# A change to a kernel

A Trainium2 kernel in raw Bass. Each change is traced through the code before it is run; then its result is given, and at the end why.

## The inputs

From the reference program:

~~~python
kernel_name = 'mk_flamingo_gated_d1_seqx_r4_356c52'
~~~

The reference program's inputs, by name, type and shape:

~~~text
x: float32 [32, 128, 512]
ctx_2048: float32 [32, 128, 512]
g_xattn: float32 [1]
g_ffn: float32 [1]
L0_xattn_q_w: float32 [512, 512]
L0_xattn_q_b: float32 [512]
L0_xattn_k_w: float32 [512, 512]
L0_xattn_k_b: float32 [512]
L0_xattn_v_w: float32 [512, 512]
L0_xattn_v_b: float32 [512]
L0_xattn_k_img_w: float32 [512, 512]
L0_xattn_k_img_b: float32 [512]
L0_xattn_v_img_w: float32 [512, 512]
L0_xattn_v_img_b: float32 [512]
L0_xattn_o_w: float32 [512, 512]
L0_xattn_o_b: float32 [512]
L0_xattn_norm_q_w: float32 [512]
L0_xattn_norm_k_w: float32 [512]
L0_xattn_norm_k_img_w: float32 [512]
L0_ffn_W_fc: float32 [2048, 512]
L0_ffn_W_proj: float32 [512, 2048]
~~~

## The kernel

This version passes the check below. Parts that the changes do not touch are left out, as marked.

~~~python
from contextlib import ExitStack
import concourse.bass as bass
from concourse import mybir
F32 = mybir.dt.float32
F16 = mybir.dt.float16
BF16 = mybir.dt.bfloat16
ALU = mybir.AluOpType
ACT = mybir.ActivationFunctionType
AX = mybir.AxisListType
RMAX = bass.bass_isa.ReduceOp.max
P = 128
LN_EPS = 1e-5
QK_EPS = 1e-6
FFN_EPS = 2.0 ** -23
TINY = 1e-30
GROUP = 64
TERNARY_CLIP = 1.001171767711639404296875e-08
X_SCALE = 2.0 ** 10
W_MAX = 2.0 ** 10
W_SUM = 2.0 ** 15
C_MAX = 2.0 ** 14
QK_SCALE = 2.0 ** 10
V_SCALE = 2.0 ** -18
LOG_P_SCALE = 9.70406052783923
R_MAX = 181.0
def gated_cross_attention_kernel(nc, x, ctx_t, gains, wq_t, wk_t, wv_t, wo_t, q_b, k_b, o_b, norm_q, norm_k, v_b,
                                 w_fc_t, w_proj_t, out):
    NT = x.shape[0]
    D = x.shape[2]
    C = D // P
    HID = w_fc_t.shape[2]
    M = HID // P
    HD = 32
    H = D // HD
    J = 4
    NG = NT // J
    R = 2 * P
    UP = 4
    LAG = 4
    NU = HID * D // (P * 512)
    TERN = 8
    PLACES = ((0, 2, 1, 1, 1, 1, 1, 1), (1,) * 8, (1,) * 8, (1, 1, 1, 1, 1, 1, 2, 0))
    TD = 5
    TABS = 6
    TAHEAD = 4
    assert C == 4 and M == 4 * UP and H == 16 and NT % J == 0 and J * TERN == 2 * NU
    stack = ExitStack()
    with stack:
        def sb(name, shape, dt=F32):
            return stack.enter_context(nc.sbuf_tensor(name, shape, dt))
        def sem(name):
            return stack.enter_context(nc.semaphore(name))
        def sems(name, n):
            return [sem(f"{name}{i}") for i in range(n)]
        banks = [stack.enter_context(nc.psum_tensor(f"bank{i}", [P, 512], F32)) for i in range(8)]
        score_ps = banks[0:4]
        q_ps, k_ps, v_ps, o_ps = score_ps
        up_ps = banks[4]
        mix_ps = banks[5]
        tr_a, tr_b = banks[6:8]
        ident = sb("ident", [P, P])
        ident_b = sb("ident_b", [P, P], BF16)
        ones_col = sb("ones_col", [P, 1])
        minus_half = sb("minus_half", [P, 2])
        group_mean = sb("group_mean", [P, P], BF16)
        gain_in = sb("gain_in", [P, 2])
        gain = sb("gain", [P, 2])
        w_hi = [sb(f"w{n}_hi", [P, C, D], F16) for n in "qkvo"]
        w_lo = [sb(f"w{n}_lo", [P, C, D], F16) for n in "qkvo"]
        w_top = sb("w_top", [P, 4])
        w_top_all = sb("w_top_all", [P, 4])
        w_step = sb("w_step", [P, 4])
        w_scale = sb("w_scale", [P, 4])
        w1 = sb("w1", [P, C, HID], BF16)
        w2 = sb("w2", [P, M, D], BF16)
        qb_sb = sb("qb_sb", [P, D])
        kb_sb = sb("kb_sb", [P, D])
        qk_norm = sb("qk_norm", [P, D])
        o_const = sb("o_const", [P, D])
# ... lines 80 to 86 left out
        o_unscale0 = sb("o_unscale0", [P, 1])
        scale_top = sb("scale_top", [P, NU])
        fc_top = sb("fc_top", [P, 1])
        fc_top_all = sb("fc_top_all", [P, 1])
# ... lines 91 to 176 left out
        gain_ready, vb_ready, wov_done, setup_dve = (sem(n) for n in ("gain_ready", "vb_ready", "wov_done", "setup_dve"))
        abs_ready, sign_ready, gsum_done, tscale_ready, tmask_ready, tsigned_ready, tern_ready = (
            sem(n) for n in ("abs_ready", "sign_ready", "gsum_done", "tscale_ready", "tmask_ready",
                             "tsigned_ready", "tern_ready"))
        fc_top_part, fc_top_spread, fc_top_ready, ffn_consts = (
            sem(n) for n in ("fc_top_part", "fc_top_spread", "fc_top_ready", "ffn_consts"))
# ... lines 183 to 202 left out
        pinv_ready, attn_ready, at_done, ahi_ready, alo_ready = (
            sem(n) for n in ("pinv_ready", "attn_ready", "at_done", "ahi_ready", "alo_ready"))
# ... lines 205 to 213 left out
        def need(eng, s, n):
            if not isinstance(n, int) or n > 0:
                eng.wait_ge(s, n)
        def held(eng, n):
            if not isinstance(n, int):
                eng.compute_val(n)
            return n
        def piece(t, f):
            return UP * t - 2 * UP + f
        def pairs_before(g, j):
            return 2 * g + j // 2 - 1
        def last_slot(t):
            return isinstance(t, int) and t == NT - 1
        def units(t, place, tern):
            before = TERN * t + sum(PLACES[t][:place]) if tern else 0
            return range(before, before + PLACES[t][place]) if tern else ()
        def ternary_bank(n):
            if n < NU:
                return up_ps
            return mix_ps if n % TERN < sum(PLACES[n // TERN][:5]) else o_ps
        def ternary_place(n):
            if n < NU:
                return w1[:, n // 4, (n % 4) * 512:(n % 4 + 1) * 512]
            return w2[:, n - NU, :]
        def ternary_stage(b):
            return (b, 2) if b < 4 else (2 + b % 2, 3 + (b - 4) // 2)
        @block.sync
        def _(sp):
            def load_tile(t, b):
                need(sp, xb_ready, t - 3)
                sp.dma_start(x_sb[b][:, :], x[bass.ds(t, 1), :, :]).then_inc(x_in[b], 16)
                need(sp, clo_ready, t - 1)
                sp.dma_start(ctx_sb[b % 2][:, :], ctx_t[bass.ds(t, 1), :, :]).then_inc(ctx_in[b % 2], 16)
            def load_ternary(b):
                if b < 4:
                    sp.wait_ge(w_lo_ready[b], 1)
                    if b == 3:
                        sp.wait_ge(wov_done, 1)
                else:
                    sp.wait_ge(sign_ready, 4 * (b - 2) + 4)
                s = ternary_stage(b)[0]
                src = w_fc_t[:, b, :] if b < 4 else w_proj_t[:, (b - 4) * 4:(b - 3) * 4, :]
                sp.dma_start(stage[s], src).then_inc(stage_in[s], 16)
            def store(t, i):
                sp.wait_ge(out_ready, t + 1)
                sp.dma_start(out[bass.ds(t, 1), :, :], out_sb[i % 2][:, :]).then_inc(out_free[i % 2], 16)
# ... lines 260 to 281 left out
            def round_of(g):
                for j in range(J):
                    t = J * g + j
                    if not isinstance(t, int) or t + 3 < NT:
                        load_tile(t + 3, (j + 3) % 4)
                    store(t - LAG, j)
# ... lines 288 to 295 left out
        def _(pe):
            def transpose4(dst, src, done):
                for c in range(C):
                    last = nc.tensor.transpose(dst[:, c * P:(c + 1) * P], src[:, c * P:(c + 1) * P], ident[:, :])
                last.then_inc(done, 1)
            def project(dst, hi, lo, w, done):
                for c in range(C):
                    col = slice(c * P, (c + 1) * P)
                    nc.tensor.matmul(dst[:, :], hi[:, col], w_hi[w][:, c, :], start=(c == 0), stop=False)
                    nc.tensor.matmul(dst[:, :], hi[:, col], w_lo[w][:, c, :], start=False, stop=False)
                    last = nc.tensor.matmul(dst[:, :], lo[:, col], w_hi[w][:, c, :], start=False, stop=(c == C - 1))
                last.then_inc(done, 1)
            def project_first(dst, hi, hi_ready, lo, lo_ready, w, done):
                pe.wait_ge(w_hi_ready, w + 1)
                for n, (rows, ready, weight) in enumerate(((hi, hi_ready, w_hi[w]), (lo, lo_ready, w_hi[w]),
                                                           (hi, w_lo_ready[w], w_lo[w]))):
                    pe.wait_ge(ready, 1)
                    for c in range(C):
                        last = nc.tensor.matmul(dst[:, :], rows[:, c * P:(c + 1) * P], weight[:, c, :],
                                                start=(n == 0 and c == 0), stop=(n == 2 and c == C - 1))
                last.then_inc(done, 1)
            def spread(dst, column, done, eye=ident):
                nc.tensor.matmul(dst[:, 0:P], column.to_broadcast([P, P]), eye[:, :], start=True, stop=True).then_inc(done, 1)
            def ffn_up(g, j, f, dst, banks=1):
                t, i, n = J * g + j, (j // 2 + 1) % 2, UP * (j % 2) + f
                if n == 0:
                    pe.wait_ge(flo_ready, t)
                    need(pe, hms_ready, pairs_before(g, j))
                need(pe, relu_ready, piece(t, f) - banks + 1)
                for u in range(2):
                    m = 2 * n + u
                    half = slice(u * R, (u + 1) * R)
                    for c in range(C):
                        w = w1[:, c, m * P:(m + 1) * P]
                        nc.tensor.matmul(dst[:, half], w, ft_hi[i][:, c, :], start=(c == 0), stop=False)
                        last = nc.tensor.matmul(dst[:, half], w, ft_lo[i][:, c, :], start=False, stop=(c == C - 1))
                last.then_inc(up_done, 1)
            def ffn_down(g, j, p, dst, waits=1):
                i, sums = j // 2, j % 2 == 0 and p == (3 if waits == 4 else 1)
                if j % 2 == 0 and (p == 0 or waits == 4):
                    n = 2 * (3 - p) if waits == 4 else 0
                    pe.wait_ge(hlo_ready, piece(J * g + j, 0) - n)
                if sums:
                    pe.wait_ge(hsum_ready, 2 * UP * pairs_before(g, j))
                    pe.wait_ge(relu_ready, piece(J * g + j, 0))
                for m in range(4 * p, 4 * p + 4):
                    row = slice(m * R + j % 2 * P, m * R + j % 2 * P + P)
                    nc.tensor.matmul(dst[:, :], ht_hi[i][:, row], w2[:, m, :], start=(m == 0), stop=False)
                    last = nc.tensor.matmul(dst[:, :], ht_lo[i][:, row], w2[:, m, :], start=False, stop=(m == M - 1))
                    if p == 3 and m == M - 1:
                        last.then_inc(down_done, 1)
                    if sums and m % 2:
                        square_sum(m % 4 // 2).then_inc(hss_done, 1)
            def square_sum(i):
                return nc.tensor.matmul(up_ps[:, i:i + 1], hh_sum[:, i * P:(i + 1) * P], ones_col[:, :], start=True, stop=True)
            def ternary(n):
                pe.wait_ge(abs_ready, n + 1)
                need(pe, tscale_ready, n)
                if ternary_bank(n) is o_ps:
                    pe.wait_ge(exp_ready, 4 * (n // TERN) + 4)
                nc.tensor.matmul(ternary_bank(n)[:, :], group_mean[:, :], abs_w[n % TABS], start=True, stop=True).then_inc(gsum_done, 1)
            def normed_rows(t, dst):
                pe.wait_ge(x1n_ready, t + 1)
                transpose4(dst, x1n, ft_done)
            def values_of(t, b):
                pe.wait_ge(plo_ready, 4 * t + b + 1)
                for u in range(4):
                    h = slice((4 * u + b) * HD, (4 * u + b + 1) * HD)
                    q = slice(u * P, (u + 1) * P)
                    nc.tensor.matmul(mix_ps[:, h], pt_hi[b % 2][:, q], v_hi[:, h], start=True, stop=False)
                    nc.tensor.matmul(mix_ps[:, h], pt_hi[b % 2][:, q], v_lo[:, h], start=False, stop=False)
                    last = nc.tensor.matmul(mix_ps[:, h], pt_lo[b % 2][:, q], v_hi[:, h], start=False, stop=True)
                last.then_inc(pv_done, 1)
            def probs_t(t, b):
                pe.wait_ge(exp_ready, 4 * t + b + 1)
                transpose4((tr_a, tr_b)[b % 2], p_sb[b], pt_done)
            def project_out(t):
                if isinstance(t, int) and t == 0:
                    pe.wait_ge(w_lo_ready[3], 1)
                if isinstance(t, int) and 2 <= t < J:
                    pe.wait_ge(tscale_ready, TERN * t + TERN)
                pe.wait_ge(alo_ready, t + 1)
                project(o_ps, at_hi, at_lo, 3, o_done)
            def spread_weight(s, dst):
                pe.wait_ge(w_top_part, s + 1)
                if s == 0:
                    pe.wait_ge(ctx_top_ready, 1)
                else:
                    pe.wait_ge(w_top_ready, s)
                spread(dst, w_top[:, s:s + 1], w_top_spread)
            def constant_row():
                pe.wait_ge(vb_ready, 1)
                pe.wait_ge(stage_in[3], 16)
                for c in range(C):
                    last = nc.tensor.matmul(mix_ps[:, :], vb_wide[:, c, :], stage[3][:, c * D:(c + 1) * D], start=(c == 0),
                                            stop=(c == C - 1))
                last.then_inc(wov_done, 1)
            def slot(g, j, tern, up, down):
                t = J * g + j
                more, first = not last_slot(t), isinstance(t, int) and t == 0
                pe.wait_ge(qn_ready, t + 1)
                if first:
                    pe.wait_ge(xlo_ready, 1)
                else:
                    pe.wait_ge(alo_ready, t)
                transpose4(tr_a, qn, qt_done)
                if not first:
                    project_out(t - 1)
                pe.wait_ge(kn_ready, t + 1)
                if more and not first:
                    pe.wait_ge(ctx_top_ready, t + 2)
                transpose4(tr_b, kn, kt_done)
                if first:
                    pe.wait_ge(w_top_ready, 4)
                    pe.wait_ge(ctx_part_ready, 2)
                    spread(up_ps[:, P:2 * P], ctx_part[:, :], ctx_spread, ident_b)
                if down:
                    ffn_down(g, j, 0, mix_ps)
                if tern and t == 2:
                    pe.wait_ge(fc_top_part, 1)
                    spread(up_ps, fc_top[:, :], fc_top_spread)
                for n in units(t, 0, tern):
                    ternary(n)
                if more:
                    pe.wait_ge(xn_ready, t + 2)
                    pe.wait_ge(qlo_ready, t + 1)
                    transpose4(tr_a, xn, xt_done)
                pe.wait_ge(qlo_ready, t + 1)
                pe.wait_ge(klo_ready, t + 1)
                pe.wait_ge(qraw_ready, t + 1)
                pe.wait_ge(kraw_ready, t + 1)
                pe.wait_ge(vlo_ready, t + 1)
                need(pe, x1_ready, t)
                for u in range(4):
                    col = slice(u * P, (u + 1) * P)
                    for n, (q, k) in enumerate(((qt_hi, kt_hi), (qt_hi, kt_lo), (qt_lo, kt_hi))):
                        for b in range(4):
                            row = slice(b * HD, (b + 1) * HD)
                            last = nc.tensor.matmul(score_ps[b][:, col], q[row, col], k[row, col], start=(n == 0),
                                                    stop=(n == 2))
                last.then_inc(s_done, 1)
                if first:
                    pe.wait_ge(ctx_top_ready, 2)
                if not tern:
                    normed_rows(t - 1, tr_b)
                for p in range(1, 4):
                    if down:
                        ffn_down(g, j, p, mix_ps)
                    for n in units(t, p, tern):
                        ternary(n)
                        if n == -1:
                            pe.wait_ge(xlo_ready, 2)
# ... lines 448 to 453 left out
                probs_t(t, 0)
                for n in units(t, 4, tern):
                    ternary(n)
                if up:
                    if tern:
                        pe.wait_ge(tern_ready, NU)
                        pe.wait_ge(fc_top_ready, 1)
                    ffn_up(g, j, 0, up_ps)
                need(pe, flo_ready, t)
                probs_t(t, 1)
                if more:
                    project(q_ps, xt_hi, xt_lo, 0, q_done)
                if down:
                    pe.wait_ge(out_ready, t - LAG + 1)
                elif first:
                    pe.wait_ge(setup_dve, 1)
                elif up:
                    pe.wait_ge(tscale_ready, TERN * t + sum(PLACES[t][:5]))
                values_of(t, 0)
                probs_t(t, 2)
                values_of(t, 1)
                for n in units(t, 5, tern):
                    ternary(n)
                if up:
                    ffn_up(g, j, 1, up_ps)
                probs_t(t, 3)
                values_of(t, 2)
                if more:
                    pe.wait_ge(clo_ready, t + 2)
                    project(k_ps, ct_hi, ct_lo, 1, k_done)
                values_of(t, 3)
                for n in units(t, 6, tern):
                    ternary(n)
                if up:
                    ffn_up(g, j, 2, up_ps)
                if not (isinstance(t, int) and t + 2 >= NT):
                    pe.wait_ge(ctx_part_ready, t + 3)
                    spread(tr_b, ctx_part[:, :], ctx_spread, ident_b)
                pe.wait_ge(attn_ready, t + 1)
                transpose4(tr_a, attn, at_done)
                if more:
                    project(v_ps, ct_hi, ct_lo, 2, v_done)
                for n in units(t, 7, tern):
                    ternary(n)
                if up:
                    ffn_up(g, j, 3, up_ps)
            pe.wait_ge(consts_ready, 5)
            pe.wait_ge(ctx_part_ready, 1)
            spread(tr_b, ctx_part[:, :], ctx_spread, ident_b)
            pe.wait_ge(xn_ready, 1)
            transpose4(tr_a, xn, xt_done)
            spread_weight(0, tr_b)
            spread_weight(1, tr_b)
            project_first(q_ps, xt_hi, xhi_ready, xt_lo, xlo_ready, 0, q_done)
            spread_weight(2, tr_b)
            project_first(k_ps, ct_hi, chi_ready, ct_lo, clo_ready, 1, k_done)
            constant_row()
            project_first(v_ps, ct_hi, chi_ready, ct_lo, clo_ready, 2, v_done)
            spread_weight(3, up_ps)
            for j in range(J):
                slot(0, j, True, j >= 2, False)
            pe.wait_ge(tern_ready, 2 * NU)
            with pe.Fori(1, NG - 1) as g:
                for j in range(J):
                    slot(g, j, False, True, True)
            for j in range(J):
                slot(NG - 1, j, False, True, True)
            project_out(NT - 1)
            for p in range(4):
                ffn_down(NG, 0, p, mix_ps)
            pe.wait_ge(klo_ready, NT)
            normed_rows(NT - 1, tr_b)
            for p in range(4):
                ffn_down(NG, 1, p, tr_a)
            for j in range(2):
                for f in range(UP):
                    ffn_up(NG, j, f, score_ps[f], 4)
            pe.wait_ge(out_ready, NT - 3)
            for p in range(4):
                ffn_down(NG, 2, p, mix_ps, 4)
            pe.wait_ge(out_ready, NT - 2)
            for p in range(4):
                ffn_down(NG, 3, p, tr_a)
        @block.scalar
        def _(act):
            def copy_hi(dst, src, done, scale=1.0):
                nc.scalar.activation(dst, src, ACT.Copy, scale=scale).then_inc(done, 1)
            def x_hi(t):
                act.wait_ge(xt_done, t + 1)
                need(act, q_done, t)
                copy_hi(xt_hi[:, :], tr_a[:, :], xhi_ready)
            def context_hi(t, par):
                act.wait_ge(ctx_scale_ready, t + 1)
                need(act, v_done, t)
                nc.scalar.activation(ct_hi[:, :], ctx_sb[par][:, :], ACT.Identity,
                                     scale=ctx_scale[:, :]).then_inc(chi_ready, 1)
            def square_sum(t, raw, raw_ready, n, total, done):
                act.wait_ge(raw_ready, t + 1)
                need(act, done, t)
                nc.scalar.activation(square_out[n][:, :], raw[:, :], ACT.Square,
                                     accum_out=total[:, :]).then_inc(done, 1)
            def v_hi_of(t):
                act.wait_ge(v_done, t + 1)
                need(act, pv_done, 4 * t)
                copy_hi(v_hi[:, :], v_ps[:, :], vhi_ready, V_SCALE)
# ... lines 559 to 569 left out
            def squares(g, j, f):
                k, n = piece(J * g + j, f), UP * (j % 2) + f
                act.wait_ge(h_ready, k + 1)
                if n == 0:
                    need(act, hss_done, 2 * pairs_before(g, j))
                    dst = hh_sum
                else:
                    need(act, hsum_ready, 2 * UP * pairs_before(g, j) + max(0, n - 2))
                    dst = hh_sb[f % 2]
                nc.scalar.activation(dst[:, :], h_sb[f % 2][:, :], ACT.Square).then_inc(hh_ready, 1)
            def ternary(n):
                if n >= 2 * NU:
                    return
                s, loads = ternary_stage(n // 4)
                if n % 4 == 0:
                    act.wait_ge(stage_in[s], 16 * loads)
                src = stage[s][:, (n % 4) * 512:(n % 4 + 1) * 512]
                need(act, gsum_done, n - TABS + 1)
                need(act, tmask_ready, n - TABS + 1)
                nc.scalar.activation(abs_w[n % TABS], src, ACT.Abs, scale=2.0).then_inc(abs_ready, 1)
                nc.scalar.activation(ternary_place(n), src, ACT.Sign).then_inc(sign_ready, 1)
            def normed_hi(t, j):
                act.wait_ge(ft_done, t + 1)
                nc.scalar.activation(ft_hi[j // 2][:, :, j % 2 * P:(j % 2 + 1) * P],
                                     tr_b[:, :].rearrange("p (c t) -> p c t", c=C), ACT.Copy).then_inc(fhi_ready, 1)
# ... lines 595 to 605 left out
            def probs_hi(t, b):
                act.wait_ge(pt_done, 4 * t + b + 1)
                need(act, pv_done, 4 * t + b - 1)
                copy_hi(pt_hi[b % 2][:, :], (tr_a, tr_b)[b % 2][:, :], phi_ready)
            def weight_sum(s):
                act.wait_ge(stage_in[s], 16)
                nc.scalar.activation(w_lo[s][:, :, :].rearrange("p c n -> p (c n)"), stage[s], ACT.Abs,
                                     accum_out=w_top[:, s:s + 1]).then_inc(w_top_part, 1)
            def weight_hi(s):
                act.wait_ge(w_scale_ready, s + 1)
                nc.scalar.activation(w_hi[s][:, :, :].rearrange("p c n -> p (c n)"), stage[s], ACT.Identity,
                                     scale=w_scale[:, s:s + 1]).then_inc(w_hi_ready, 1)
            def slot(g, j, tern, up, down):
                t = J * g + j
                more, first = not last_slot(t), isinstance(t, int) and t == 0
                started = isinstance(t, int) and t == 2
                act.wait_ge(qt_done, t + 1)
                need(act, s_done, t)
# ... lines 624 to 628 left out
                if more and not first:
                    context_hi(t + 1, (j + 1) % 2)
                for n in units(t, 0, tern):
                    ternary(n + TAHEAD)
                if more:
                    x_hi(t + 1)
# ... lines 635 to 637 left out
                exps(t, 0)
                for n in units(t, 1, tern):
                    ternary(n + TAHEAD)
                exps(t, 1)
                if not first:
                    normed_hi(t - 1, (j - 1) % J)
                for n in units(t, 2, tern):
                    ternary(n + TAHEAD)
                exps(t, 2)
                probs_hi(t, 0)
                exps(t, 3)
                for n in units(t, 3, tern):
                    ternary(n + TAHEAD)
                probs_hi(t, 1)
                if up:
# ... lines 653 to 655 left out
                    squares(g, j, 0)
                for n in units(t, 4, tern):
                    ternary(n + TAHEAD)
                probs_hi(t, 2)
                if more:
# ... lines 661 to 664 left out
                if up:
                    squares(g, j, 1)
                for n in units(t, 5, tern):
                    ternary(n + TAHEAD)
                if more:
                    square_sum(t + 1, k_raw, kraw_ready, 1, k_ss, kss_ready)
                if up:
                    relu_hi(g, j, 2, up_ps)
                for n in units(t, 6, tern):
                    ternary(n + TAHEAD)
                act.wait_ge(at_done, t + 1)
                need(act, o_done, t)
# ... lines 677 to 681 left out
                if up:
                    relu_hi(g, j, 3, up_ps)
                for n in units(t, 7, tern):
                    ternary(n + TAHEAD)
            for s in range(3):
                weight_hi(s)
# ... lines 688 to 696 left out
            for n in range(TAHEAD):
                ternary(n)
            v_hi_of(0)
            for j in range(J):
# ... lines 701 to 715 left out
        def _(dve):
            def sub_lo(dst, src, hi, hi_ready, n, done):
                dve.wait_ge(hi_ready, n)
                nc.vector.tensor_tensor(dst, src, hi, ALU.subtract).then_inc(done, 1)
            def row_stats(src, raw, mv, pair, done, n):
                first = held(dve, 4 * n + 1)
                nc.vector.bn_stats(raw[:, :], src).then_inc(done, 1)
                dve.wait_ge(consts_ready, 5)
                dve.wait_ge(done, first)
                nc.vector.bn_aggr(mv[:, :], raw[:, :]).then_inc(done, 1)
                dve.wait_ge(done, 4 * n + 2)
                nc.vector.tensor_scalar(pair[:, 0:1], mv[:, 0:1], -1.0, None, ALU.mult).then_inc(done, 1)
                nc.vector.tensor_scalar(pair[:, 1:2], mv[:, 1:2], LN_EPS, X_SCALE ** -2, ALU.add,
                                        ALU.mult).then_inc(done, 1)
            def x_stats(t, b, times):
                dve.wait_ge(x_in[b], 16 * times)
                need(dve, xn_ready, t)
                row_stats(x_sb[b][:, :], ln1_raw, ln1_mv, ln1_in, ln1_ready, t)
            def context_max(t, par, times):
                dve.wait_ge(ctx_in[par], 16 * times)
                need(dve, ctx_spread, t)
                nc.vector.tensor_reduce(ctx_part[:, :], ctx_sb[par][:, :], AX.X, ALU.max,
                                        apply_absolute_value=True).then_inc(ctx_part_ready, 1)
            def context_top(t, spread=tr_b):
                dve.wait_ge(ctx_spread, t + 1)
                need(dve, ctx_step_ready, 3 * t)
                nc.vector.tensor_reduce(ctx_top[:, :], spread[:, 0:P], AX.X, ALU.max).then_inc(ctx_top_ready, 1)
            def output_scale(par, top):
                return nc.vector.tensor_scalar(o_unscale[par][:, :], top[:, :], TINY, o_unscale0[:, :], ALU.max, ALU.mult)
            def context_scale(t, par):
# ... lines 746 to 752 left out
                nc.vector.tensor_scalar(k_unscale[:, :], ctx_top[:, :], TINY, k_unscale0[:, :], ALU.max,
                                        ALU.mult).then_inc(ctx_step_ready, 1)
                if isinstance(t, int) and t == 0:
                    nc.vector.tensor_copy(ctx_top0[:, :], ctx_top[:, :]).then_inc(ctx_step_ready, 1)
                else:
                    output_scale(par, ctx_top).then_inc(ctx_step_ready, 1)
                dve.wait_ge(ctx_step_ready, 3 * t + 3)
                nc.vector.reciprocal(ctx_scale[:, :], ctx_step[:, :]).then_inc(ctx_scale_ready, 1)
            def x_lo(t):
                need(dve, q_done, t)
                sub_lo(xt_lo[:, :], tr_a[:, :], xt_hi[:, :], xhi_ready, t + 1, xlo_ready)
            def context_lo(t, par):
                dve.wait_ge(chi_ready, t + 1)
                dve.wait_ge(ctx_scale_ready, t + 1)
                need(dve, v_done, t)
                nc.vector.scalar_tensor_tensor(out=ct_lo[:, :], in0=ctx_sb[par][:, :], scalar=ctx_scale[:, :],
                                               in1=ct_hi[:, :], op0=ALU.mult, op1=ALU.subtract).then_inc(clo_ready, 1)
            def q_out(t):
                dve.wait_ge(q_done, t + 1)
                need(dve, qn_ready, t)
                nc.vector.scalar_tensor_tensor(out=q_raw[:, :], in0=q_ps[:, :], scalar=q_unscale[:, :], in1=qb_sb[:, :],
                                               op0=ALU.mult, op1=ALU.add).then_inc(qraw_ready, 1)
            def k_out(t):
                dve.wait_ge(k_done, t + 1)
                need(dve, kn_ready, t)
                nc.vector.scalar_tensor_tensor(out=k_raw[:, :], in0=k_ps[:, :], scalar=k_unscale[:, :], in1=kb_sb[:, :],
                                               op0=ALU.mult, op1=ALU.add).then_inc(kraw_ready, 1)
            def k_norm(t):
                dve.wait_ge(krms_ready, t + 1)
                need(dve, kt_done, t)
                nc.vector.scalar_tensor_tensor(out=kn[:, :], in0=k_raw[:, :], scalar=k_rms[:, :], in1=qk_norm[:, :],
                                               op0=ALU.mult, op1=ALU.mult).then_inc(kn_ready, 1)
            def v_lo_of(t):
                dve.wait_ge(vhi_ready, t + 1)
                need(dve, pv_done, 4 * t)
                nc.vector.scalar_tensor_tensor(out=v_lo[:, :], in0=v_ps[:, :], scalar=V_SCALE, in1=v_hi[:, :],
                                               op0=ALU.mult, op1=ALU.subtract).then_inc(vlo_ready, 1)
            def hidden(g, j, f):
                k = piece(J * g + j, f)
                dve.wait_ge(relu_ready, k + 1)
                need(dve, hh_ready, k - 1)
                need(dve, hlo_ready, k - 1)
                nc.vector.tensor_tensor(h_sb[f % 2][:, :], relu_sb[f % 2][:, :], relu_sb[f % 2][:, :],
                                        ALU.mult).then_inc(h_ready, 1)
            def hidden_lo(g, j, f):
                k = piece(J * g + j, f)
                n = UP * (j % 2) + f
                i = (j // 2 + 1) % 2
                dve.wait_ge(h_ready, k + 1)
                sub_lo(ht_lo[i][:, n * 512:(n + 1) * 512], h_sb[f % 2][:, :], ht_hi[i][:, n * 512:(n + 1) * 512], hhi_ready,
                       k + 1, hlo_ready)
            def ffn_out(g, j, src):
                dve.wait_ge(down_done, J * g + j - LAG + 1)
                dve.wait_ge(hgain_ready, pairs_before(g, j))
                dve.wait_ge(out_free[j % 2], 16 * (2 * g - 1 + j // 2))
                nc.vector.scalar_tensor_tensor(out=out_sb[j % 2][:, :], in0=src[:, :], scalar=h_gain[:, j % 2:j % 2 + 1],
                                               in1=x1[j][:, :], op0=ALU.mult, op1=ALU.add).then_inc(out_ready, 1)
            def hidden_mean_square(g, j):
                n = pairs_before(g, j)
                dve.wait_ge(hss_done, 2 * n)
                nc.vector.tensor_scalar(h_ms[:, :], up_ps[:, 0:2], ms_scale[:, :], FFN_EPS, ALU.mult,
                                        ALU.add).then_inc(hms_ready, 1)
            def ternary(n):
                dve.wait_ge(gsum_done, n + 1)
                need(dve, tsigned_ready, n - TD + 1)
                if n < NU:
                    last = nc.vector.tensor_scalar(t_scale[n % TD], ternary_bank(n)[:, :], TERNARY_CLIP, None, ALU.max,
                                                   ALU.max, accum_out=scale_top[:, n:n + 1])
                else:
                    last = nc.vector.tensor_scalar(t_scale[n % TD], ternary_bank(n)[:, :], TERNARY_CLIP, None, ALU.max)
                last.then_inc(tscale_ready, 1)
                dve.wait_ge(tscale_ready, n + 1)
                need(dve, tern_ready, n - TD + 1)
                nc.vector.tensor_tensor(t_mask[n % TD], abs_w[n % TABS], t_scale[n % TD], ALU.is_gt).then_inc(tmask_ready, 1)
            def normed_lo(t, j):
                dve.wait_ge(fhi_ready, t + 1)
                col = slice(j % 2 * P, (j % 2 + 1) * P)
                nc.vector.tensor_tensor(ft_lo[j // 2][:, :, col], tr_b[:, :].rearrange("p (c t) -> p c t", c=C),
                                        ft_hi[j // 2][:, :, col], ALU.subtract).then_inc(flo_ready, 1)
            def score_top(t, b):
                if b == 0:
                    dve.wait_ge(s_done, t + 1)
                    need(dve, exp_ready, 4 * t)
                nc.vector.tensor_reduce(s_top[:, b:H:4], score_ps[b][:, :].rearrange("p (u k) -> p u k", k=P), AX.X,
                                        ALU.max).then_inc(top_ready, 1)
                dve.wait_ge(top_ready, 4 * t + b + 1)
                nc.vector.tensor_scalar(exp_bias[:, b:H:4], s_top[:, b:H:4], neg_exp_scale[:, :], LOG_P_SCALE, ALU.mult,
                                        ALU.add).then_inc(bias_ready, 1)
            def probs_lo(t, b):
                need(dve, pv_done, 4 * t + b - 1)
                sub_lo(pt_lo[b % 2][:, :], (tr_a, tr_b)[b % 2][:, :], pt_hi[b % 2][:, :], phi_ready, 4 * t + b + 1, plo_ready)
            def x1_out(t, j):
                dve.wait_ge(o_done, t + 1)
                dve.wait_ge(xb_ready, t + 1)
                nc.vector.scalar_tensor_tensor(out=x1[j][:, :], in0=o_ps[:, :], scalar=o_unscale[j % 2][:, :], in1=xb[:, :],
                                               op0=ALU.mult, op1=ALU.add).then_inc(x1_ready, 1)
            def x1_stats(t, j):
                dve.wait_ge(x1_ready, t + 1)
                need(dve, x1n_ready, t)
                row_stats(x1[j][:, :], ln2_raw, ln2_mv, ln2_in, ln2_ready, t)
            def attention(t):
                dve.wait_ge(pv_done, 4 * t + 4)
                dve.wait_ge(pinv_ready, t + 1)
                need(dve, at_done, t)
                nc.vector.tensor_tensor(attn[:, :].rearrange("p (h d) -> p h d", d=HD),
                                        mix_ps[:, :].rearrange("p (h d) -> p h d", d=HD),
                                        p_inv[:, :].unsqueeze(2).to_broadcast([P, H, HD]), ALU.mult).then_inc(attn_ready, 1)
            step = [0]
            def chain(ins):
                step[0] += 1
                ins.then_inc(dve_step, 1)
                dve.wait_ge(dve_step, step[0])
            def weight_max(s):
                dve.wait_ge(stage_in[s], 16)
                nc.vector.tensor_reduce(w_top[:, s:s + 1], stage[s], AX.X, ALU.max,
                                        apply_absolute_value=True).then_inc(w_top_part, 1)
            def weight_scale(s, spread):
                dve.wait_ge(w_top_spread, s + 1)
                nc.vector.tensor_reduce(w_top_all[:, s:s + 1], spread[:, 0:P], AX.X, ALU.max).then_inc(w_top_ready, 1)
                dve.wait_ge(w_top_ready, s + 1)
                nc.vector.tensor_scalar(w_step[:, s:s + 1], w_top_all[:, s:s + 1], TINY, 1.0 / (W_MAX if s < 3 else W_SUM), ALU.max,
                                        ALU.mult).then_inc(w_step_ready, 1)
                dve.wait_ge(w_step_ready, s + 1)
                nc.vector.reciprocal(w_scale[:, s:s + 1], w_step[:, s:s + 1]).then_inc(w_scale_ready, 1)
            def weight_lo(s):
                dve.wait_ge(w_scale_ready, s + 1)
                dve.wait_ge(w_hi_ready, s + 1)
                nc.vector.scalar_tensor_tensor(out=w_lo[s][:, :, :].rearrange("p c n -> p (c n)"), in0=stage[s],
                                               scalar=w_scale[:, s:s + 1],
                                               in1=w_hi[s][:, :, :].rearrange("p c n -> p (c n)"), op0=ALU.mult,
                                               op1=ALU.subtract).then_inc(w_lo_ready[s], 1)
            def output_constants():
                dve.wait_ge(gain_ready, 1)
                chain(nc.vector.tensor_tensor(tmp_c[:, 0:1], w_step[:, 2:3], w_step[:, 3:4], ALU.mult))
                chain(nc.vector.tensor_scalar(o_unscale0[:, :], tmp_c[:, 0:1], gain[:, 0:1], 1.0 / (V_SCALE * C_MAX), ALU.mult,
                                              ALU.mult))
                chain(output_scale(0, ctx_top0))
            def constant_row():
                dve.wait_ge(wov_done, 1)
                chain(nc.vector.tensor_tensor(o_const[:, :], mix_ps[:, :], ob_in[:, :], ALU.add))
                chain(nc.vector.tensor_scalar(o_const[:, :], o_const[:, :], gain[:, 0:1], None, ALU.mult))
                nc.vector.memset(tmp_c[:, 2:3], 0.0).then_inc(setup_dve, 1)
            def next_stats(t, g, j):
                x_stats(t, j % 4, g + 1 + j // J)
                context_max(t, j % 2, 2 * g + 1 + j // 2)
# ... lines 898 to 908 left out
            def slot(g, j, tern, up, down):
                t = J * g + j
                more, first = not last_slot(t), isinstance(t, int) and t == 0
                started = isinstance(t, int) and t == 2
                two_more = not (isinstance(t, int) and t + 2 >= NT)
                need(dve, s_done, t)
                sub_lo(qt_lo[:, :], tr_a[:, :], qt_hi[:, :], qhi_ready, t + 1, qlo_ready)
# ... lines 916 to 919 left out
                sub_lo(kt_lo[:, :], tr_b[:, :], kt_hi[:, :], khi_ready, t + 1, klo_ready)
                for n in units(t, 0, tern):
                    ternary(n)
                if first:
                    x_lo(1)
# ... lines 925 to 935 left out
                for b in range(4):
                    score_top(t, b)
                    for n in units(t, b, tern and b > 0):
                        ternary(n)
                if first:
                    context_lo(1, 1)
                if down and j % 2 == 0:
                    hidden_mean_square(g, j)
                if two_more and not tern:
                    next_stats(t + 2, g, j + 2)
                if not first:
                    normed_lo(t - 1, (j - 1) % J)
                if started:
                    ffn_scales()
                if down:
                    ffn_out(g, j, mix_ps)
                probs_lo(t, 0)
                if two_more and tern:
                    next_stats(t + 2, g, j + 2)
                for n in units(t, 4, tern):
                    ternary(n)
                probs_lo(t, 1)
                if up:
                    hidden(g, j, 0)
                    hidden_lo(g, j, 0)
                if more:
                    q_out(t + 1)
                probs_lo(t, 2)
                for n in units(t, 5, tern):
                    ternary(n)
                if up:
                    hidden(g, j, 1)
                probs_lo(t, 3)
                if up:
                    hidden_lo(g, j, 1)
                dve.wait_ge(exp_ready, 4 * t + 4)
                need(dve, attn_ready, t)
                nc.vector.reciprocal(p_inv[:, :], p_sum[:, :]).then_inc(pinv_ready, 1)
                if first:
                    weight_lo(3)
                if more:
                    k_out(t + 1)
                attention(t)
                if more:
                    k_norm(t + 1)
                for n in units(t, 6, tern):
                    ternary(n)
                if up:
                    hidden(g, j, 2)
                    hidden_lo(g, j, 2)
                if two_more:
                    context_top(t + 2)
                need(dve, o_done, t)
                sub_lo(at_lo[:, :], tr_a[:, :], at_hi[:, :], ahi_ready, t + 1, alo_ready)
                for n in units(t, 7, tern):
                    ternary(n)
                if more:
                    v_lo_of(t + 1)
                if up:
                    hidden(g, j, 3)
                if isinstance(t, int) and t == 1:
                    dve.wait_ge(tscale_ready, NU)
                    nc.vector.tensor_reduce(fc_top[:, :], scale_top[:, :], AX.X, ALU.max).then_inc(fc_top_part, 1)
            nc.vector.memset(ones_col[:, :], 1.0).then_inc(consts_ready, 1)
            nc.vector.memset(minus_half[:, :], -0.5).then_inc(consts_ready, 1)
            chain(nc.vector.memset(group_mean[:, :], 0.0))
            for r in range(0, P, GROUP):
                nc.vector.memset(group_mean[r:r + GROUP, r:r + GROUP], 0.5 / GROUP).then_inc(consts_ready, 1)
            for i in range(2):
                nc.vector.memset(tmp_c[:, i:i + 1], 0.0).then_inc(out_free[i], 16)
            dve.wait_ge(consts_ready, 5)
            x_stats(0, 0, 1)
            context_max(0, 0, 1)
            context_top(0)
            weight_max(0)
            weight_scale(0, tr_b)
            weight_max(1)
            x_lo(0)
            weight_scale(1, tr_b)
            chain(nc.vector.tensor_scalar(k_unscale0[:, :], w_step[:, 1:2], 1.0 / C_MAX, None, ALU.mult))
            context_scale(0, 0)
            chain(nc.vector.tensor_scalar(q_unscale[:, :], w_step[:, 0:1], 1.0 / X_SCALE, None, ALU.mult))
            weight_lo(0)
            context_lo(0, 0)
            weight_max(2)
            dve.wait_ge(small_in, 16 * 7)
            chain(nc.vector.tensor_copy(vb_wide, vb_col[:, :].unsqueeze(2).to_broadcast([P, C, P])))
            nc.vector.memset(tmp_c[:, 3:4], 0.0).then_inc(vb_ready, 1)
            q_out(0)
            weight_scale(2, tr_b)
            weight_lo(1)
            weight_lo(2)
            k_out(0)
            dve.wait_ge(norms_ready, 1)
            chain(nc.vector.tensor_reduce(qk_top[:, :], qk_norm[:, :], AX.X, ALU.max, apply_absolute_value=True))
            chain(nc.vector.tensor_scalar(qk_top[:, :], qk_top[:, :], TINY, None, ALU.max))
            chain(nc.vector.reciprocal(qk_inv[:, :], qk_top[:, :]))
            chain(nc.vector.tensor_scalar(qk_norm[:, :], qk_norm[:, :], qk_inv[:, :], QK_SCALE, ALU.mult, ALU.mult))
            unit = float(HD) ** -0.5 / QK_SCALE ** 2
            chain(nc.vector.tensor_scalar(exp_scale[:, :], qk_top[:, :], unit, None, ALU.mult))
            chain(nc.vector.tensor_scalar(neg_exp_scale[:, :], qk_top[:, :], -unit, None, ALU.mult))
            k_norm(0)
            x_stats(1, 1, 1)
            context_max(1, 1, 1)
            weight_scale(3, up_ps)
            v_lo_of(0)
            for j in range(J):
                slot(0, j, True, j >= 2, False)
            dve.wait_ge(tern_ready, 2 * NU)
            with dve.Fori(1, NG - 1) as g:
                for j in range(J):
                    slot(g, j, False, True, True)
            for j in range(J):
                slot(NG - 1, j, False, True, True)
            hidden_lo(NG - 1, J - 1, 3)
            x1_out(NT - 1, J - 1)
            x1_stats(NT - 1, J - 1)
            hidden_mean_square(NG, 0)
            ffn_out(NG, 0, mix_ps)
            normed_lo(NT - 1, J - 1)
            ffn_out(NG, 1, tr_a)
            for j in range(2):
                for f in range(UP):
                    hidden(NG, j, f)
                    hidden_lo(NG, j, f)
            hidden_mean_square(NG, 2)
            ffn_out(NG, 2, mix_ps)
            ffn_out(NG, 3, tr_a)
        @block.gpsimd
        def _(pool):
            def norm_rows(t, src, pair, pair_ready, rstd, rstd_ready, dst, done):
                count = held(pool, t + 1)
                if isinstance(t, int) and t == 0:
                    pool.wait_ge(consts_ready, 5)
                pool.wait_ge(pair_ready, 4 * t + 4)
                need(pool, done, t)
                nc.gpsimd.tensor_tensor(rstd[:, :], pair[:, 1:2], minus_half[:, 0:1], ALU.pow).then_inc(rstd_ready, 1)
                pool.wait_ge(consts_ready, 5)
                pool.wait_ge(rstd_ready, count)
                nc.gpsimd.tensor_scalar(dst, src, pair[:, 0:1], rstd[:, :], ALU.add, ALU.mult).then_inc(done, 1)
            def rms(t, ss, ss_ready, ms, ms_ready, scale, out_rms, done, used):
                count, before = held(pool, t + 1), held(pool, t)
                pool.wait_ge(consts_ready, 5)
                pool.wait_ge(ss_ready, count)
                need(pool, used, before)
                nc.gpsimd.tensor_scalar(ms[:, :], ss[:, :], scale ** -2 / D, QK_EPS * scale ** -2, ALU.mult,
                                        ALU.add).then_inc(ms_ready, 1)
                pool.wait_ge(ms_ready, count)
                nc.gpsimd.tensor_tensor(out_rms[:, :], ms[:, :], minus_half[:, 0:1], ALU.pow).then_inc(done, 1)
            def x_norm(t, b):
                need(pool, xt_done, t)
                norm_rows(t, x_sb[b][:, :], ln1_in, ln1_ready, ln1_rstd, ln1_rstd_ready, xn[:, :], xn_ready)
            def q_norm(t):
                rms(t, q_ss, qss_ready, q_ms, qms_ready, QK_SCALE, q_rms, qrms_ready, qn_ready)
                count, before = held(pool, t + 1), held(pool, t)
                pool.wait_ge(consts_ready, 5)
                pool.wait_ge(qrms_ready, count)
                need(pool, qt_done, before)
                nc.gpsimd.tensor_scalar(qn[:, :], q_raw[:, :], q_rms[:, :], 1.0, ALU.mult, ALU.mult).then_inc(qn_ready, 1)
            def k_rms_of(t):
                rms(t, k_ss, kss_ready, k_ms, kms_ready, 1.0, k_rms, krms_ready, kn_ready)
            def hidden_sum(g, j, f):
                n = UP * (j % 2) + f
                if n == 0:
                    return
                pool.wait_ge(hh_ready, piece(J * g + j, f) + 1)
                need(pool, hsum_ready, 2 * UP * pairs_before(g, j) + n - 1)
                nc.gpsimd.tensor_tensor(hh_sum[:, :], hh_sum[:, :], hh_sb[f % 2][:, :], ALU.add).then_inc(hsum_ready, 1)
                if n == 2 * UP - 1:
                    pool.wait_ge(hsum_ready, 2 * UP * pairs_before(g, j) + n)
                    nc.gpsimd.tensor_tensor(hh_sum[:, 0:R], hh_sum[:, 0:R], hh_sum[:, R:2 * R], ALU.add).then_inc(hsum_ready, 1)
            def hidden_gain(g, j):
                n = held(pool, pairs_before(g, j))
                t = J * g + j
                pool.wait_ge(hms_ready, n)
                nc.gpsimd.tensor_tensor(h_rms[:, :], h_ms[:, :], minus_half[:, :], ALU.pow).then_inc(hrms_ready, 1)
                pool.wait_ge(consts_ready, 5)
                pool.wait_ge(hrms_ready, n)
                nc.gpsimd.tensor_scalar(h_gain[:, :], h_rms[:, :], out_gain[:, :], 1.0, ALU.mult,
                                        ALU.mult).then_inc(hgain_ready, 1)
            def ternary(n):
                pool.wait_ge(sign_ready, n + 1)
                pool.wait_ge(tscale_ready, n + 1)
                nc.gpsimd.tensor_tensor(ternary_place(n), ternary_place(n), t_scale[n % TD], ALU.mult).then_inc(tsigned_ready, 1)
                pool.wait_ge(tsigned_ready, n + 1)
                pool.wait_ge(tmask_ready, n + 1)
                nc.gpsimd.tensor_tensor(ternary_place(n), ternary_place(n), t_mask[n % TD], ALU.mult).then_inc(tern_ready, 1)
            def x1_norm(t, j):
                need(pool, ft_done, t)
                norm_rows(t, x1[j][:, :], ln2_in, ln2_ready, ln2_rstd, ln2_rstd_ready, x1n[:, :], x1n_ready)
            def rows_plus_constant(t, j):
                need(pool, x1_ready, t)
                nc.gpsimd.tensor_tensor(xb[:, :], x_sb[j][:, :], o_const[:, :], ALU.add).then_inc(xb_ready, 1)
            def slot(g, j, tern, up, down):
                t = J * g + j
                more, first = not last_slot(t), isinstance(t, int) and t == 0
                started = isinstance(t, int) and t == 2
                if up and not started:
                    hidden_sum(g, j - 1, 3)
                if not first:
                    x1_norm(t - 1, (j - 1) % J)
                if not first:
                    rows_plus_constant(t, j)
                for n in units(t, 0, tern):
                    ternary(n)
                if down and j % 2 == 0:
                    hidden_gain(g, j)
                for p in range(1, 4):
                    for n in units(t, p, tern):
                        ternary(n)
                if not (isinstance(t, int) and t + 2 >= NT):
                    x_norm(t + 2, (j + 2) % 4)
                for p in range(4, 6):
                    for n in units(t, p, tern):
                        ternary(n)
                if up:
                    hidden_sum(g, j, 0)
                if more:
                    q_norm(t + 1)
                if up:
                    hidden_sum(g, j, 1)
                if more:
                    k_rms_of(t + 1)
                if first:
                    pool.wait_ge(setup_dve, 1)
                    rows_plus_constant(0, 0)
                for n in units(t, 6, tern):
                    ternary(n)
                if up:
                    hidden_sum(g, j, 2)
                for n in units(t, 7, tern):
                    ternary(n)
            nc.gpsimd.memset(ident[:, :], 0.0).then_inc(zeros_ready, 1)
            pool.wait_ge(zeros_ready, 1)
# ... lines 1170 to 1193 left out
def kernel(x, ctx_2048, g_xattn, g_ffn, L0_xattn_q_w, L0_xattn_q_b, L0_xattn_k_w, L0_xattn_k_b, L0_xattn_v_w,
# ... lines 1195 to 1199 left out
    def chunks(w_t):
        return np.ascontiguousarray(w_t.reshape(-1, P, w_t.shape[1]).transpose(1, 0, 2))
    def rows(v):
        return np.ascontiguousarray(np.broadcast_to(np.asarray(v).reshape(1, -1), (P, np.asarray(v).size)))
# ... lines 1204 to 1219 left out
    args = {n: nc.dram_tensor(f"in_{n}", a.shape, mybir.dt.from_np(a.dtype), kind="ExternalInput").ap()
            for n, a in ins.items()}
    out = nc.dram_tensor("out", x.shape, F32, kind="ExternalOutput").ap()
# ... lines 1223 to 1226 left out
~~~

## The check

Each version is built for the chip and then run in the instruction-level simulator with its race detector on. The run must end, and the outputs must be finite and agree with the reference within bounds. A version can fail by a data race, a semaphore race, a deadlock, NaN or inf, wrong values, a read of memory that it has not written, or a refusal by the build. The simulator fills memory that was never written with NaN and refuses most reads of bytes that still belong to an earlier tile.

## Change 1, to the kernel above

~~~diff
--- before.py
+++ after.py
@@ -39,7 +39,7 @@
     LAG = 4
     NU = HID * D // (P * 512)
     TERN = 8
-    PLACES = ((0, 2, 1, 1, 1, 1, 1, 1), (1,) * 8, (1,) * 8, (1, 1, 1, 1, 1, 1, 2, 0))
+    PLACES = ((0, 2, 1, 1, 1, 1, 1, 1),) + ((1,) * 8,) * 3
     TD = 5
     TABS = 6
     TAHEAD = 4
@@ -335,6 +335,10 @@
                 if j % 2 == 0 and (p == 0 or waits == 4):
                     n = 2 * (3 - p) if waits == 4 else 0
                     pe.wait_ge(hlo_ready, piece(J * g + j, 0) - n)
+                if j == 0 and p == 1:
+                    pe.wait_ge(tern_ready, 2 * NU)
+                elif j == 0 and p == 0:
+                    pe.wait_ge(tern_ready, NU + NU // 4)
                 if sums:
                     pe.wait_ge(hsum_ready, 2 * UP * pairs_before(g, j))
                     pe.wait_ge(relu_ready, piece(J * g + j, 0))
@@ -512,7 +516,6 @@
             spread_weight(3, up_ps)
             for j in range(J):
                 slot(0, j, True, j >= 2, False)
-            pe.wait_ge(tern_ready, 2 * NU)
             with pe.Fori(1, NG - 1) as g:
                 for j in range(J):
                     slot(g, j, False, True, True)
@@ -804,6 +807,8 @@
             def ffn_out(g, j, src):
                 dve.wait_ge(down_done, J * g + j - LAG + 1)
                 dve.wait_ge(hgain_ready, pairs_before(g, j))
+                if j == 0:
+                    dve.wait_ge(tern_ready, 2 * NU)
                 dve.wait_ge(out_free[j % 2], 16 * (2 * g - 1 + j // 2))
                 nc.vector.scalar_tensor_tensor(out=out_sb[j % 2][:, :], in0=src[:, :], scalar=h_gain[:, j % 2:j % 2 + 1],
                                                in1=x1[j][:, :], op0=ALU.mult, op1=ALU.add).then_inc(out_ready, 1)
@@ -976,10 +981,10 @@
                 if more:
                     k_out(t + 1)
                 attention(t)
-                if more:
-                    k_norm(t + 1)
                 for n in units(t, 6, tern):
                     ternary(n)
+                if more:
+                    k_norm(t + 1)
                 if up:
                     hidden(g, j, 2)
                     hidden_lo(g, j, 2)
@@ -1041,7 +1046,6 @@
             v_lo_of(0)
             for j in range(J):
                 slot(0, j, True, j >= 2, False)
-            dve.wait_ge(tern_ready, 2 * NU)
             with dve.Fori(1, NG - 1) as g:
                 for j in range(J):
                     slot(g, j, False, True, True)
~~~

### Trace

1. Hunks in order.
 - `PLACES`: row 3 goes from `(1,1,1,1,1,1,2,0)` to eight ones, so the last unit moves from place 6 to place 7. Touches `ternary_bank`, `o_ps`, `abs_w`, `tscale_ready`.
 - `ffn_down`: `j == 0` gains `tern_ready` waits: `NU + NU // 4` at p 0, `2 * NU` at p 1. Touches `w2`.
 - PE: `tern_ready >= 2 * NU` before the loop is removed.
 - `ffn_out`: gains the same wait at `j == 0`.
 - DVE slot: `k_norm(t+1)` moves behind `ternary` of place 6.
 - DVE: the wait before its loop is removed.

2. Numbers. C = 4 gives D = 512, and M = 16 gives HID = 2048, so NU = 2048·512/65536 = 16. J·TERN = 32 = 2·NU holds. Units 0–15 fill `w1` and units 16–31 fill `w2`; tile 3 owns 24–31. Previously place 6 held 30 and 31; now place 6 holds 30 and place 7 holds 31. `sum(PLACES[3][:5])` stays 5, so units 24–28 use `mix_ps` and 29–31 use `o_ps`. ACT at place 7 calls `ternary(35)`, which returns at `n >= 2 * NU`.

3. Do the new `ffn_down` waits cover `w2`? p = 0 reads `w2[:, 0..3, :]`, units 16–19, completed at `tern_ready` 20 = 16 + 4. p = 1 reads m = 4..7 and waits for 32; p 2 and 3 follow on the same queue. The first consumer is slot 4, j = 0; later calls find the count already at 32. Covered.

4. Can those waits deadlock? Pool's last unit is in its slot 3, place 7. It needs DVE's unit 31 for scale and mask, which needs the PE matmul of unit 31 in slot 3. That matmul precedes the PE wait of slot 4. Pool's `hidden_sum` calls before it depend on slot 3 pieces. No cycle appears in the printed lines.

5. Does moving `k_norm` close a cycle? In slot t, place 6 on DVE needs `gsum_done` from PE place 6, which comes after `values_of(t, 3)`. PE waits for `kn_ready` of t+2 only in slot t+1. `k_norm` still follows `k_out(t+1)`, and `krms_ready` comes from Pool before its place 6. The move is harmless.

6. What did the removed PE wait also protect? Unit 31 on PE writes `o_ps` at place 7. DVE reads that bank with `nc.vector.tensor_scalar(t_scale[n % TD], ternary_bank(n)[:, :], ...)`. The next writer is `project_out(3)` in slot 4, `project(o_ps, at_hi, at_lo, 3, o_done)` with start at c = 0.

7. Does `project_out` guard it? `if isinstance(t, int) and 2 <= t < J` adds `tscale_ready >= 32` for t = 3 only when t is a Python int. Slot 4 is traced in `pe.Fori(1, NG - 1) as g`, where t − 1 = J·g − 1 is a loop expression, so the branch is skipped. By contrast `project_out(2)` in slot 3 is an int and waits for 24, which covers unit 23.

8. Does `alo_ready >= 4` order it? DVE slot 3 runs place 6 (unit 30), `k_norm`, `hidden`, `context_top`, then `sub_lo(at_lo...)` raising `alo_ready` to 4, and only then `for n in units(t, 7, tern)`, unit 31. So the increment precedes the read. In the old layout unit 31 stood at place 6, before that increment.

9. Remaining PE waits between the unit 31 matmul and `project_out(3)`: `ffn_up(0, 3, 3)` needs `relu_ready` ≥ 7 − 1 + 1 = 7, raised by ACT's piece 6, which stands before ACT's place 6 (the body of `relu_hi` is left out, but DVE's unit 31 stands later than what slot 3's piece 2 needs). Slot 4 asks for `qn_ready` 5, from Pool's `q_norm(4)`, before Pool's places 6 and 7, and `alo_ready` 4. The unit 31 matmul itself needed `tscale_ready` 31, unit 30 only. `kn_ready`, `vlo_ready` and the new `tern_ready` waits all come after `project_out(3)`.

10. Consequence. DVE may still be reading `o_ps` for unit 31 while PE starts writing. The Trainium skill's PSUM page says engines need a semaphore per bank and quadrant, since a TensorE write against a VectorE read there is a collision. Nothing orders these two.

11. Other places. `mix_ps`: PE's wait on `attn_ready` 4 in slot 3 precedes `ffn_down(1, 0, 0)`, and `attention(3)` follows DVE units 24–28. `up_ps`: units stop at 15. The `ffn_out` wait is already implied by `down_done`.

12. Forecast. The one fault found is PE's `project_out(3)` overwriting `o_ps` against DVE's read for unit 31, both traced to slots 3 and 4 with no connecting wait. It assumes that slot 4 lies in the loop. The race detector should report it before any wrong value is compared.

Verdict before the run: it fails with a data race (chance of passing: 8 in 100).

### Result

The version failed with a data race.

~~~text
PsumBankConflict: PSUM bank conflict (core 0): PE WRITE(bank3) and the earlier DVE READ(bank3) both use PSUM bank 3, partitions 0-31, and nothing orders them: the earlier instruction is DVE instruction #299 and engine PE is only synchronized with DVE instructions through #298.
Prior Instruction I-6425 : DVE TensorScalarPtr wait:S[tsigned_ready]>=27 out=[dt.bfloat16@t_scale1_set:[[512, 128], [1, 512]]] in=[dt.float32@bank3_set:[[512, 128], [1, 512]], 0.000000010011717677116394] op0=AluOpType.max reverse0=False op1=AluOpType.bypass reverse1=False apply_transpose=False is_tensor_scalar_addr=False is_scalar_tensor_tensor=False is_tensor_tensor_scan=False negate_second_output=False  update:S[tscale_ready]++1
Current Instruction I-1364 :  PE Matmult wait:S[alo_ready]>=R[PE_tmp_1353] out=[dt.float32@bank3_set:[[512, 128], [1, 512]]] in=[dt.float16@wo_hi_set:[[2048, 128], [1, 512]], dt.float16@at_hi_set:[[512, 128], [1, 128]]] start_tensor_calc=True stop_tensor_calc=False tile_size=(128, 128) tile_position=(0, 0) 
~~~

## Trying a fix

Steps 6 to 10 found this: PE's `project_out(3)`, I-1364, waits only for `alo_ready` and overwrites bank3, which is `o_ps`, beside DVE #299, unit 31's read. A repair can supply `tscale_ready >= 2 * NU` on PE; once before `pe.Fori` suffices.

~~~diff
--- before.py
+++ after.py
@@ -517,4 +517,5 @@
             for j in range(J):
                 slot(0, j, True, j >= 2, False)
+            pe.wait_ge(tscale_ready, 2 * NU)
             with pe.Fori(1, NG - 1) as g:
                 for j in range(J):
~~~

The 32nd increment of `tscale_ready` is attached to unit 31's read of `o_ps`, so every later PE write comes after it. No deadlock is expected: PE has already issued the matmul of unit 31 and all of slot 3, and the old wait here needed more. The masks of `w2` stay behind the new `tern_ready` waits. The remaining risk is memory shared in left-out lines that the removed waits protected. Chance of passing: 85 in 100.

The patched version passed the check.

The run confirms that `tscale_ready >= 2 * NU` before `pe.Fori` orders the read of unit 31 before `project_out(3)`, and that it closes no deadlock; the patched version was not run on a chip. It cures the fault. It orders slightly more than the fault needs: slot 4's transpose of `qn` into `tr_a` now waits too. A wait just before `project_out(t - 1)`, at `j == 0`, would leave that transpose free. Left-out lines remain unread.

## Why change 1 failed

The rule is in the message and on the Trainium skill's PSUM page: a TensorE write and a VectorE access of one bank and quadrant need a semaphore between them. Before the change, unit 31 stood ahead of the `alo_ready` increment, and the `tern_ready` wait before PE's loop covered its read as well.

Overlap raises `PSUM_COLLISION`, and a late read would take the projection as a scale. A chip is exposed whenever DVE lags (not run).

The trace in hindsight. One detail of step 4 is loose: Pool's first call in slot 3, `hidden_sum(g, j - 1, 3)`, waits for the last piece of slot 2. Steps 7 to 9 decided the case and hold. Recounted: units 29–31 lie in `o_ps`, `project_out(2)` waits for 24, and `relu_ready` 7 is reached by piece 6. The register in the message's wait settles the assumption in step 12 that slot 4 lies in the loop. Step 9 touched the left-out `relu_hi`, but the message confirms its conclusion. The conclusions of steps 3 to 5 and 11 fit the patched version, which keeps those edits and passed.

To carry over. When a read of a PSUM bank moves behind the semaphore increment that the bank's next writer waits for, or a wait before a loop is removed, check that the guard on the bank's next writer is still emitted when the index is a loop expression, since an `isinstance(t, int)` test drops it.
